# A change to a kernel

A Trainium2 kernel in raw Bass. Each change is traced through the code before it is run; then its result is given, and at the end why.

## The inputs

From the reference program:

~~~python
kernel_name = 'mk_adaln_d1_jaxref_r4_93bb07'
~~~

The reference program's inputs, by name, type and shape:

~~~text
L0_attn_x: float32 [4, 1024, 256]
L0_attn_Wq: float32 [256, 256]
L0_attn_Wk: float32 [256, 256]
L0_attn_Wv: float32 [256, 256]
L0_attn_Wo: float32 [256, 256]
L0_ffn_gate_w: float32 [16, 256]
L0_ffn_w_gate: float32 [16, 256, 128]
L0_ffn_w_up: float32 [16, 256, 128]
L0_ffn_w_down: float32 [16, 128, 256]
L0_ffn_ws_gate: float32 [256, 128]
L0_ffn_ws_up: float32 [256, 128]
L0_ffn_ws_down: float32 [128, 256]
L0_c: float32 [4, 256]
L0_wmod: float32 [256, 1536]
~~~

## The kernel

This version passes the check below. Parts that the changes do not touch are left out, as marked.

~~~python
from contextlib import ExitStack
import concourse.bass as bass
from concourse import mybir
ALU = mybir.AluOpType
ACT = mybir.ActivationFunctionType
AX = mybir.AxisListType
F32 = mybir.dt.float32
BF16 = mybir.dt.bfloat16
I32 = mybir.dt.int32
U32 = mybir.dt.uint32
ds = bass.ds
SP, PE = mybir.EngineType.SP, mybir.EngineType.PE
P = 128
MASKED = -1e30
EPS = 1e-5
SATURATED = 16.6355
UNROLL = 4
def bass_adaln_attention_moe(nc, x, wq, wk, wv, wo, gate_w, w_gate, w_up, w_down, ws_gate, ws_up,
                             ws_down, cond, w_mod, out):
    B, T, D = x.shape
    NE, _, M = w_gate.shape
    H, SINKS, WINDOW = 16, 4, 128
    DH = D // H
    SCALE = DH ** -0.5
    TOPK, ROUTE_SCALE = 2, 2.5
    C = D // P
    CH = H // C
    HG = H // 4
    TPB = T // P
    TILES = B * TPB
    GROUP = 4
    GPB = TPB // GROUP
    CAP = B * T // P + 1
    MAX_TILES = (B * T * TOPK - NE) // P + NE
    MAX_TILES += -MAX_TILES % UNROLL
    MIN_TILES = B * T * TOPK // P
    SURE = MIN_TILES + UNROLL
    SPARE = SURE + 2 * UNROLL - MIN_TILES
    TABLE = MAX_TILES + UNROLL
    ROWS = (NE * CAP + SPARE) * P
    NB = B * SINKS
    DA = DH + 1
    DX = D + 2
    NPAD = NE + SPARE
    HALVES = B * GPB
    SEG = HALVES * NE
    PER_HALF = GROUP * P * TOPK // P
    ROUND = 2.0 ** 23
    NR = NE + 2 * M
    assert WINDOW == P and D == 2 * P and M == P and H * SINKS == 64
    with ExitStack() as ctx:
        def sb(name, shape, dt=F32):
            return ctx.enter_context(nc.sbuf_tensor(name, shape, dt))
        def sem(name):
            return ctx.enter_context(nc.semaphore(name))
        slots = nc.dram_tensor("slots", (ROWS, DX), F32, kind="Internal").ap()
        ys = nc.dram_tensor("ys", (TOPK * B * T + NPAD * P, D), F32, kind="Internal").ap()
        mod_rows_out = nc.dram_tensor("mod_rows_out", (B, 4 * D), F32, kind="Internal").ap()
        bank = [ctx.enter_context(nc.psum_tensor(f"bank{i}", [P, 512], F32)) for i in range(8)]
# ... lines 60 to 89 left out
        w_gu = sb("w_gu", [P, NE * C * 2 * M])
        w_dn = sb("w_dn", [P, NE * D])
        w_now = sb("w_now", [P, 2, C, 2 * M])
# ... lines 93 to 99 left out
        GA, SB_, CB, GB = range(4)
        NORMED = slice(0, 2), slice(2, TPB - 1), slice(TPB - 1, TPB)
# ... lines 102 to 104 left out
        def norm_no(b, n):
            return norms.index(f"{n}{b}") + 1
        PT_BANK = 6, 6, 4, 6, 5
# ... lines 108 to 191 left out
        y_sb = pt_flat[:, 0:UNROLL * D].rearrange("p (k d) -> p k d", d=D)
        row_i = sb("row_i", [P, SURE + UNROLL], I32)
        PAIR = 2
        PAIRS = TILES // PAIR
        AHEAD = 2 * (HALVES - 2)
        got_mem = [h_flat[:, n * 1024:(n + 1) * 1024] for n in range(2)]
        got_mem += [wmod_flat[:, n * 1024:(n + 1) * 1024] for n in range(3)] + [pt_flat[:, 1024:2048]]
        RING = len(got_mem)
# ... lines 200 to 202 left out
        LAG = 2 * UNROLL
        def half_loaded(h):
            return (h + 1) * PER_HALF + NE
        def weigh_at(t):
            d, odd = divmod(t - half_loaded(0) - LAG - 2, 2)
            return d if d >= 0 and not odd and d < TILES else None
        KEEP = half_loaded(0) + 2 * LAG + UNROLL
        def first_bank(d):
            return bank[4] if d < HEAD else bank[d % 2]
        HEAD = sum(weigh_at(t) is not None for t in range(SURE))
# ... lines 213 to 225 left out
        S = {n: sem(n) for n in names}
# ... lines 227 to 234 left out
        def got_sem(p):
            if p < AHEAD + 2:
                return got_in[p % RING], 16 * PAIR * (p // RING + 1)
            return ld_x[p - AHEAD - 2], 16 + 16 * PAIR
        def got(d, n):
            return got_pair[d // PAIR][:, d % PAIR, n, :]
        def xcols(t):
            return xs[:, ds(t * D, D)]
        def mbc(b, kind, n=1):
            return mod_bc[:, ds(b * (4 * D) + kind * D, n * D)]
        class Chain:
            def __init__(self, eng, s, i=0, per=0, at=0):
                self.eng, self.s, self.i, self.per, self.n = eng, s, i, per, at
            def done(self, ins, alone=False):
                ins.then_inc(self.s, 1)
                self.n += 1
                wait = wait_apart if alone else type(self.eng).wait_ge
                wait(self.eng, self.s, self.i * self.per + self.n)
        def wait_apart(eng, s, value):
            eng.wait_ge(s, value)
            if not isinstance(value, int):
                eng.sem_inc(S["waited_apart"], 1)
        def row_col(t):
            return t if t < SURE - 1 else SURE + t % UNROLL
        def pad_rows(j):
            return pads[:, 2 * j:2 * j + DX]
        def pad_experts(eng, engine, first):
            rows = nc.values_load_multi_w_load_instructions(
                misc[0:1, first:first + NE // 2], (engine,), min_val=0, max_val=ROWS - P,
                skip_runtime_bounds_check_because="a count of at most all tokens, on its expert's first row")[1]
            for j, row in enumerate(rows):
                eng.dma_start(slots[ds(row, P), :], pad_rows(first + j)).then_inc(S["pad_dmas"], 16)
        def tile_count(eng):
            eng.wait_ge(S["tables"], 3)
            last4 = eng.value_load(misc[0:1, NE:NE + 1], min_val=SURE // UNROLL,
                                   max_val=MAX_TILES // UNROLL - 1)
            return last4, eng.snap(last4 + 1)
        def table(engine, first, n, top):
            return nc.values_load_multi_w_load_instructions(
                tab[0:1, ds(first, n)], (engine,), min_val=0, max_val=top,
                skip_runtime_bounds_check_because="the experts' numbers and tiles are clamped where the table is made")[1]
        block = ctx.enter_context(nc.Block())
        @block.sync
        def _(sp):
# ... lines 279 to 309 left out
            for n, w in enumerate((w_gate, w_up)):
                for c in range(C):
                    sp.dma_start(gu[:, :, c, n * M:(n + 1) * M],
                                 w[:, c * P:(c + 1) * P, :].rearrange("e p m -> p e m")).then_inc(S["ld_exp"], 16)
            sp.dma_start(w_dn[:].rearrange("p (e n) -> p e n", n=D),
                         w_down.rearrange("e p n -> p e n")).then_inc(S["ld_exp"], 16)
            sp.wait_ge(S["const"], N_CONST)
            for s in range(SPARE):
# ... lines 318 to 322 left out
            def load(row, k):
                sp.dma_start(xt[:, k, :], slots[ds(row, P), :]).then_inc(xt_in[k], 16)
            def load_rows(d):
                p, i = divmod(d, PAIR)
                sp.dma_start(got_pair[p][:, i], ys[d * TOPK * P:(d + 1) * TOPK * P, :]
                             .rearrange("(p n) d -> p n d", n=TOPK)).then_inc(got_sem(p)[0], 16)
            def save(t, n):
                sp.wait_ge(S["out_ready"], t + n)
                b, j = divmod(t, TPB)
                sp.dma_start(out[b, j * P:(j + n) * P, :].rearrange("(t p) d -> p t d", p=P),
                             xs[:, t * D:(t + n) * D].rearrange("p (t d) -> p t d", d=D)).then_inc(S["saved"], 16)
            def half_done(h):
                for k in range(UNROLL):
                    sp.wait_ge(y_out[k], half_loaded(h) // UNROLL * 16)
            loaded = kept = 0
            for t in range(SURE):
# ... lines 339 to 345 left out
                if n > 0:
                    sp.wait_ge(ex_tr_ps[k], n)
                    sp.wait_ge(row_ready[k], n)
                load(rows[k], k)
                if weigh_at(t + 1) is not None:
# ... lines 351 to 359 left out
            with sp.Fori(SURE // UNROLL, fours) as u:
                rows = table(SP, u * UNROLL + TABLE, UNROLL, ROWS - P)
                for k in range(UNROLL):
                    wait_apart(sp, ex_tr_ps[k], u)
                    wait_apart(sp, row_ready[k], u)
                    load(rows[k], k)
            for d in range(loaded, AHEAD * PAIR):
# ... lines 367 to 372 left out
            for k in range(UNROLL):
                wait_apart(sp, y_out[k], fours * 16)
                wait_apart(sp, xt_in[k], fours * 16)
            for d in range(AHEAD * PAIR, TILES):
                load_rows(d)
# ... lines 378 to 383 left out
        def _(pool):
# ... lines 385 to 426 left out
            c.done(pool.iota(pads[:, D::2], pattern=[[P, NPAD]], base=TOPK * B * T - 1, channel_multiplier=1,
                             allow_small_or_imprecise_dtypes=True))
            c.done(pool.memset(ones_row[:], 1.0))
            c.done(pool.iota(expert_no[:], pattern=[[1, NE]], base=0, channel_multiplier=0,
                             allow_small_or_imprecise_dtypes=True))
            c.done(pool.iota(expert_row[:], pattern=[[CAP * P, NE]], base=0, channel_multiplier=0,
                             allow_small_or_imprecise_dtypes=True))
            c.done(pool.iota(tile_no[:], pattern=[[0, 1]], base=0, channel_multiplier=1,
                             allow_small_or_imprecise_dtypes=True))
            c.done(pool.memset(seg_step[:], 1.0))
            c.done(pool.memset(seg_step[:, NE - 1:SEG - 1:NE], 1.0 - NE))
            assert c.n == N_CONST
            def rsqrt(b, n, r):
                pool.wait_ge(S["ln_veps"], norm_no(b, n))
                pool.tensor_tensor(rstd[:, r], veps[:, r], minus_half[:, r], ALU.pow).then_inc(S["ln_rstd"], 1)
            def scatter(j):
                for k in range(TOPK):
                    pool.indirect_dma_start(
                        out=slots, out_offset=bass.IndirectOffsetOnAxis(ap=slot_i[:, k, j:j + 1], axis=0),
                        in_=h_sb[:, j, :], in_offset=None).then_inc(scattered[j // 2], 16)
            def norms_ahead(b):
                pool.wait_ge(S["ln_veps"], norm_no(b, "a"))
                pool.tensor_tensor(at_rs[:, 1:2], at_rs[:, 0:1], minus_half[:, 0:1], ALU.pow)\
                    .then_inc(S["ln_rstd"], 1)
                rsqrt(b, 0, NORMED[0])
# ... lines 452 to 471 left out
                scatter(2)
                scatter(3)
            pool.wait_ge(S["slots_ready"], B * GPB)
            for j in range(GROUP, TPB):
                scatter(j)
            def put(col, k):
                pool.indirect_dma_start(out=ys, out_offset=bass.IndirectOffsetOnAxis(ap=row_i[:, col:col + 1], axis=0),
                                        in_=y_sb[:, k, :], in_offset=None).then_inc(y_out[k], 16)
            def add_out(d):
                pool.wait_ge(S["gated_ready"], d + 1)
                pool.tensor_tensor(xcols(d), xcols(d), got(d, 0), ALU.add).then_inc(S["out_ready"], 1)
            for t in range(SURE):
                pool.wait_ge(ex_y_sb[t % UNROLL], t // UNROLL + 1)
                put(row_col(t), t % UNROLL)
                d = weigh_at(t - 2)
                if d is not None:
                    add_out(d)
                if t == SURE - UNROLL:
                    last4, fours = tile_count(pool)
            with pool.Fori(SURE // UNROLL, fours) as u:
                n = pool.snap(u + 1)
                for k in range(UNROLL):
                    wait_apart(pool, ex_y_sb[k], n)
                    put(row_col(SURE + k), k)
            for d in range(sum(weigh_at(t - 2) is not None for t in range(SURE)), TILES):
                add_out(d)
        @block.scalar
        def _(act):
            copy = lambda o, i: act.activation(o, i, ACT.Copy)
            act.dma_start(wmod_sb[:], w_mod.rearrange("(c p) n -> p c n", p=P)).then_inc(S["ld_wmod"], 16)
            for b in range(B):
                act.dma_start(sm_q[b * SINKS:(b + 1) * SINKS, :], x[b, T - P - SINKS:T - P, :])\
                    .then_inc(S["ld_small"], 16)
            act.wait_ge(S["ld_cond"], 16)
            act.activation(cond_act[:], cond_in[:], ACT.Silu).then_inc(S["cond_ready"], 1)
            act.wait_ge(S["setup_t"], 1)
            copy(cond_t[:].rearrange("p c b -> p (c b)"), bank[0][:, 0:C * B]).then_inc(S["cond_ready"], 1)
            act.wait_ge(S["sm_gate_ps"], 1)
            copy(sm_ga[:], bank[6][0:NB, 0:D]).then_inc(S["sm_gate_sb"], 1)
            act.wait_ge(S["sm_sub"], 1)
            act.activation(sm_p[:], sm_p[:], ACT.Exp, scale=SCALE).then_inc(S["sm_exp"], 1)
            act.wait_ge(S["sm_ptp"], 1)
            copy(sm_pt[:].rearrange("p b n -> p (b n)"), bank[5][0:H * SINKS, 0:B * NB]).then_inc(S["sm_ptr"], 1)
            act.wait_ge(S["sm_otp"], 1)
            copy(sm_ot[:].rearrange("p c n -> p (c n)"), bank[7][:, 0:C * NB]).then_inc(S["sm_otr"], 1)
            act.wait_ge(S["const"], N_CONST)
            def tanh(b, j):
                act.wait_ge(S["gu_ps"], b * TPB + j)
                act.activation(sg[:, (j - 1) % UNROLL, :], bank[1][:, NE:NE + M], ACT.Tanh, scale=0.5)\
                    .then_inc(S["tanh_ready"], 1)
            def act_copy(b, j):
                act.wait_ge(S["aps_ready"], b * TPB + j - 1)
                copy(act_t[:, (j - 2) % UNROLL, :], bank[2][:, 0:P]).then_inc(S["act_t_sb"], 1)
            def h_copy(b, j):
                act.wait_ge(S["tr_ps"], b * TPB + j + 1)
                copy(ht[:, j % UNROLL, :, :].rearrange("p c n -> p (c n)"), bank[0][:, 0:D]).then_inc(S["tr_sb"], 1)
            def at_exp(b, g):
                act.wait_ge(S["at_sub"], b * (HG + 1) + g + 1)
                if g == HG:
                    act.activation(p_sink[:], p_sink[:], ACT.Exp, scale=SCALE).then_inc(S["at_exp"], 1)
                    return
                for i in range(4):
                    h = 4 * g + i
                    last = act.activation(p_win[:, h, :], bank[4 + g % 2][:, i * P:(i + 1) * P], ACT.Exp, scale=SCALE,
                                          bias=less_max[:, h:h + 1])
                last.then_inc(S["at_exp"], 1)
            def at_probs(b, g):
                act.wait_ge(S["at_pt"], b * (HG + 1) + g + 1)
                if g < HG:
                    copy(pt_win[:, 4 * g:4 * g + 4, :].rearrange("p h n -> p (h n)"), bank[PT_BANK[g]][:])\
                        .then_inc(S["at_pts"], 1)
                else:
                    copy(pt_sink[:], bank[PT_BANK[g]][0:H * SINKS, 0:P]).then_inc(S["at_pts"], 1)
            def second_keys(b, heads):
                for i in heads:
                    last = act.activation(kt_bd[:, 1, i, :], bank[4][:, 2 * P:3 * P], ACT.Copy,
                                          scale=own_rows[:, i:i + 1])
                if i == CH - 1:
                    last.then_inc(S["at_qs"], 1)
            for b in range(B):
                if b > 0:
                    tanh(b, 0)
                act.wait_ge(S["at_q"], b + 1)
                copy(qt[:].rearrange("p c n -> p (c n)"), bank[4][:, 0:D]).then_inc(S["at_qs"], 1)
                second_keys(b, range(0, 3))
                if b > 0:
# ... lines 558 to 560 left out
                act.wait_ge(S["at_v"], b + 1)
                copy(v_aug[:, :, 0:DH], bank[6][:, 0:D].rearrange("p (h s) -> p h s", s=DH))\
                    .then_inc(S["at_vs"], 1)
                tanh(b, 1)
# ... lines 565 to 587 left out
                act.wait_ge(S["at_ot"], b + 1)
                copy(o_t[:].rearrange("p c n -> p (c n)"), bank[6][:, 0:D]).then_inc(S["at_ots"], 1)
                act_copy(b, 5)
                h_copy(b, 5)
# ... lines 592 to 597 left out
            tanh(B, 0)
            act_copy(B, 0)
            act_copy(B, 1)
            act.wait_ge(S["tables"], 1)
            pad_experts(act, mybir.EngineType.Activation, NE // 2)
            act.activation(e_neg[:], val_all[:].rearrange("p k t -> p (k t)"), ACT.Exp, scale=-1.0)\
                .then_inc(S["e_ready"], 1)
            act.activation(silu_first[:], ones_row[0:1, 0:1], ACT.Silu)
            act.wait_ge(S["tables"], 2)
            def ex_h(k, n):
                act.wait_ge(ex_tr_ps[k], n)
                copy(ht[:, k, :, :].rearrange("p c n -> p (c n)"), bank[k % 2][:, 0:D]).then_inc(ex_ht[k], 1)
            def ex_weights(k, e):
                copy(w_now[:, k % 2, :, :], w_gu[:].rearrange("p (c n) -> p c n", c=C)[:, :, ds(e, 2 * M)])\
                    .then_inc(ex_w[k], 1)
            def ex_s(k, n):
                act.wait_ge(ex_gu_ps[k], n)
                act.activation(sg[:, k, :], bank[2 + k % 2][:, 0:P], ACT.Silu).then_inc(ex_silu[k], 1)
            def weigh(d):
                act.wait_ge(*got_sem(d // PAIR))
                if d > 0:
                    act.wait_ge(S["both_ready"], d if d < HEAD else d - 1)
                act.activation(first_bank(d)[:, 0:D], got(d, 0), ACT.Copy, scale=w_tok[:, d:d + 1])\
                    .then_inc(S["part_ready"], 1)
            act.wait_ge(S["ld_exp"], 16 * (2 * C + 1))
            ACTE = mybir.EngineType.Activation
            e = table(ACTE, 0, UNROLL, (NE - 1) * 2 * M)
            ex_weights(0, e[0])
            ex_h(0, 1)
            for t in range(SURE):
                k, n = t % UNROLL, t // UNROLL + 1
                if k == UNROLL - 1:
                    e = table(ACTE, t + 1, UNROLL, (NE - 1) * 2 * M)
                ex_weights((k + 1) % UNROLL, e[(k + 1) % UNROLL])
                if t < SURE - 1:
                    ex_h((k + 1) % UNROLL, n if k < UNROLL - 1 else n + 1)
                ex_s(k, n)
                d = weigh_at(t)
                if d is not None:
                    weigh(d)
                if t == SURE - UNROLL:
                    last4, fours = tile_count(act)
            with act.Fori(SURE // UNROLL, fours) as u:
                e = table(ACTE, u * UNROLL + 1, UNROLL, (NE - 1) * 2 * M)
                n = act.snap(u + 1)
                ex_h(0, n)
                for k in range(UNROLL - 1):
                    ex_weights(k + 1, e[k])
                    ex_h(k + 1, n)
                    ex_s(k, n)
                ex_weights(0, e[UNROLL - 1])
                ex_s(UNROLL - 1, n)
            for k in (UNROLL - 2, UNROLL - 1):
                wait_apart(act, ex_ht[k], fours)
            for d in range(HEAD, TILES):
                weigh(d)
        @block.tensor
        def _(pe):
            mm = nc.tensor.matmul
            def transpose(o, i):
                n = i.shape[0]
                return nc.tensor.transpose(o, i, ident[0:n, 0:n])
            def at_tr(b):
                pe.wait_ge(S["at_xn"], b + 1)
                for k in range(C):
                    last = transpose(bank[7][:, k * P:(k + 1) * P], at_xn_sb[:, k * P:(k + 1) * P])
                last.then_inc(S["at_xnt"], 1)
# ... lines 665 to 742 left out
            def at_qkv(b):
                pe.wait_ge(S["at_h"], b * C + C)
                for w, c, o, s in ((wk_sb, 0, bank[5][:, 0:P], "at_k"), (wq_sb, 0, bank[4][:, 0:P], None),
                                   (wq_sb, 1, bank[4][:, P:2 * P], None), (wk_sb, 1, bank[4][:, 2 * P:3 * P], "at_q")):
                    for k in range(C):
                        last = mm(o, w[:, k, c * P:(c + 1) * P], at_ht[:, k, :], start=(k == 0), stop=(k == C - 1))
                    if s:
                        last.then_inc(S[s], 1)
                for k in range(C):
                    last = mm(bank[6][:, 0:D], at_ht[:, k, :], wv_sb[:, k, :], start=(k == 0), stop=(k == C - 1))
                last.then_inc(S["at_v"], 1)
            def at_sinks(b):
                pe.wait_ge(S["at_qs"], b * 2 + 1)
                for c in range(C):
                    last = mm(bank[7][:, c * CH * SINKS:(c + 1) * CH * SINKS], qt[:, c, :],
                              sink_kt[:, c, :, ds(b * SINKS, SINKS)], start=True, stop=True)
                last.then_inc(S["at_log"], 1)
            def at_logits(b, g):
                o = bank[4 + g % 2][:]
                if g >= 2:
                    pe.wait_ge(S["at_exp"], b * (HG + 1) + g - 1)
                if g == 0:
                    pe.wait_ge(S["at_ks"], b + 1)
                    pe.wait_ge(S["at_qs"], b * 2 + 2)
                mm(o, ident_b[:], causal_b[:].unsqueeze(1).to_broadcast([P, 4, P]), start=True, stop=False,
                   skip_group_check=True)
                c, i = divmod(4 * g, CH)
                mm(o, qt[:, c, :], kt_bd[:, c, i:i + 4, :].rearrange("p i n -> p (i n)"), start=False, stop=True,
                   skip_group_check=True).then_inc(S["at_log"], 1)
            def at_probs_t(b, g):
                (wait_apart if g == HG else type(pe).wait_ge)(pe, S["at_exp"], b * (HG + 1) + g + 1)
                if g in (1, 3):
                    pe.wait_ge(S["at_pts"], b * (HG + 1) + (g + 1) // 2)
                if g == HG:
                    transpose(bank[PT_BANK[g]][0:H * SINKS, 0:P], p_sink[:].rearrange("q h k -> q (h k)"))\
                        .then_inc(S["at_pt"], 1)
                    return
                for i in range(4):
                    last = transpose(bank[PT_BANK[g]][:, i * P:(i + 1) * P], p_win[:, 4 * g + i, :])
                last.then_inc(S["at_pt"], 1)
            def at_values(b):
                wait_apart(pe, S["at_pts"], b * (HG + 1) + HG + 1)
                mm(bank[7][:, 0:H * DA], pt_sink[:], sink_v[:, ds(b * (H * DA), H * DA)], start=True, stop=False,
                   skip_group_check=True)
                for h in range(H):
                    last = mm(bank[7][:, h * DA:(h + 1) * DA], pt_win[:, h, :], v_aug[:, h, :], start=False,
                              stop=(h == H - 1), skip_group_check=True)
                last.then_inc(S["at_o"], 1)
            def at_out_t(b):
                pe.wait_ge(S["at_on"], b + 1)
                for k in range(C):
                    last = transpose(bank[6][:, k * P:(k + 1) * P],
                                     o_n[:].rearrange("q h s -> q (h s)")[:, k * P:(k + 1) * P])
                last.then_inc(S["at_ot"], 1)
            def at_project(b):
                pe.wait_ge(S["at_ots"], b + 1)
                for k in range(C):
                    last = mm(bank[5][:, 0:D], o_t[:, k, :], wo_sb[:, k, :], start=(k == 0), stop=(k == C - 1))
                last.then_inc(S["at_out"], 1)
            def tr(b, j):
                pe.wait_ge(S["h_ready"], b * TPB + j + 1)
                for k in range(C):
                    last = transpose(bank[0][:, k * P:(k + 1) * P], h_sb[:, j, k * P:(k + 1) * P])
                last.then_inc(S["tr_ps"], 1)
            def gate_up(b, j, first=False):
                pe.wait_ge(S["tr_sb"], b * TPB + j)
                if not first or j >= 2:
                    pe.wait_ge(S["act_ready"], b * TPB + j - 1)
                    pe.wait_ge(S["lg_ready"], b * TPB + j - 1)
                for k in range(C):
                    last = mm(bank[1][:, 0:NR], ht[:, (j - 1) % UNROLL, k, :], w_route[:, k, :],
                              start=(k == 0), stop=(k == C - 1))
                last.then_inc(S["gu_ps"], 1)
            def act_tr(b, j, first=False):
                pe.wait_ge(S["act_ready"], b * TPB + j - 1)
                if not first or j >= 3:
                    pe.wait_ge(S["act_t_sb"], b * TPB + j - 2)
                transpose(bank[2][:, 0:P], act_sb[:, (j - 2) % UNROLL, :]).then_inc(S["aps_ready"], 1)
            def down(b, j, first=False):
                pe.wait_ge(S["act_t_sb"], b * TPB + j - 2)
                if j == 3:
                    pe.wait_ge(S["wsd_ready"], b + 1)
                if not first or j >= 4:
                    pe.wait_ge(S["y_added"], b * TPB + j - 3)
                if j == 2 or j == GROUP + 2:
                    pe.wait_ge(S["rank_read"], b * GPB + j // GROUP)
                mm(bank[3][:, 0:D], act_t[:, (j - 3) % UNROLL, :], wsd_gated[:], start=True, stop=True)\
                    .then_inc(S["y_ps"], 1)
# ... lines 831 to 909 left out
            pe.wait_ge(S["rt_ch"], RT_CH * GPB * B - AFTER_COUNTED)
            mm(bank[0][:, 0:SEG], ones_b[:], counted_b[:, 1:, :].rearrange("p l e -> p (l e)"), start=True, stop=True)\
                .then_inc(S["cnt_ps"], 1)
            pe.wait_ge(S["seg_ready"], 1)
            mm(bank[4][:, 0:2 * P], ones_b[:], seg_diag[:].rearrange("p n t -> p (n t)"), start=True, stop=True)\
                .then_inc(S["seg_ps"], 1)
            down(B, 2)
            pe.wait_ge(S["tables"], 2)
            pe.wait_ge(S["ld_exp"], 16 * (2 * C + 1))
            def ex_tr(k, n):
                pe.wait_ge(xt_in[k], n * 16)
                for c in range(C):
                    last = transpose(bank[k % 2][:, c * P:(c + 1) * P], xt[:, k, c * P:(c + 1) * P])
                last.then_inc(ex_tr_ps[k], 1)
            def ex_gu(k, n):
                pe.wait_ge(ex_ht[k], n)
                for half in range(2):
                    for c in range(C):
                        last = mm(bank[2 + k % 2][:, half * P:(half + 1) * P],
                                  w_now[:, k % 2, c, half * M:(half + 1) * M],
                                  ht[:, k, c, :], start=(c == 0), stop=(c == C - 1))
                last.then_inc(ex_gu_ps[k], 1)
            def ex_dn(k, e, n):
                pe.wait_ge(ex_act_sb[k], n)
                mm(bank[6 + k % 2][:, 0:D], act_t[:, k, :], w_dn[:, ds(e, D)], start=True, stop=True)\
                    .then_inc(ex_y_ps[k], 1)
            e = table(PE, 0, UNROLL, (NE - 1) * 2 * M)
            ex_tr(0, 1)
            for t in range(SURE):
                k, n = t % UNROLL, t // UNROLL + 1
                if t < SURE - 1:
                    ex_tr((k + 1) % UNROLL, n if k < UNROLL - 1 else n + 1)
                if t == 1:
                    pe.wait_ge(S["y_added"], TILES)
                ex_gu(k, n)
                if t >= 1:
                    ex_dn((k - 1) % UNROLL, e[(k - 1) % UNROLL], n if k >= 1 else n - 1)
                if k == 0 and t > 0:
                    e = table(PE, t, UNROLL, (NE - 1) * 2 * M)
                if t == SURE - UNROLL:
                    last4, fours = tile_count(pe)
            with pe.Fori(SURE // UNROLL, fours) as u:
                e = table(PE, u * UNROLL - 1, UNROLL + 1, (NE - 1) * 2 * M)
                n = pe.snap(u + 1)
                ex_tr(0, n)
                ex_dn(UNROLL - 1, e[0], u)
                for k in range(UNROLL):
                    if k < UNROLL - 1:
                        ex_tr(k + 1, n)
                    ex_gu(k, n)
                    if k >= 1:
                        ex_dn(k - 1, e[k], n)
            e = table(PE, last4 * UNROLL + UNROLL - 1, 1, (NE - 1) * 2 * M)
            ex_dn(UNROLL - 1, e[0], fours)
        @block.vector
        def _(dve):
# ... lines 966 to 968 left out
            def at_norm(b, at):
                at.done(v.bn_stats(at_stats[:], xcols(b * TPB + TPB - 1)), alone=True)
                at.done(v.bn_aggr(at_mv[:], at_stats[:]))
                v.tensor_scalar(at_rs[:, 0:1], at_mv[:, 1:2], EPS, None, ALU.add).then_inc(S["ln_veps"], 1)
            def at_xn(b):
                dve.wait_ge(S["ln_rstd"], norm_no(b, "a"))
                v.tensor_scalar(at_xn_sb[:], xcols(b * TPB + TPB - 1), at_mv[:, 0:1], at_rs[:, 1:2], ALU.subtract,
                                ALU.mult).then_inc(S["at_xn"], 1)
            def at_modulate(b):
                dve.wait_ge(S["at_xnt"], b + 1)
                for k in range(C):
                    v.tensor_scalar(at_ht[:, k, :], bank[7][:, k * P:(k + 1) * P],
                                    mod_col[:, ds(b + (C + k) * B, 1)], mod_col[:, ds(b + k * B, 1)],
                                    ALU.mult, ALU.add).then_inc(S["at_h"], 1)
            def at_keys(b):
                dve.wait_ge(S["at_k"], b + 1)
                v.tensor_tensor(kt_bd[:, 0, :, :], bank[5][:, 0:P].unsqueeze(1).to_broadcast([P, CH, P]),
                                own_rows[:].unsqueeze(2).to_broadcast([P, CH, P]), ALU.mult).then_inc(S["at_ks"], 1)
            def at_sink_max(b, at):
                dve.wait_ge(S["at_log"], b * (HG + 1) + 1)
                at.done(v.tensor_reduce(m_sink[:], ls, AX.X, ALU.max))
            def at_less_max(b, g, at):
                dve.wait_ge(S["at_log"], b * (HG + 1) + g + 2)
                hs = slice(4 * g, 4 * g + 4)
                at.done(v.tensor_reduce(m_win[:, hs], lws[g], AX.X, ALU.max))
                at.done(v.tensor_tensor(m_all[:, hs], m_win[:, hs], m_sink[:, hs], ALU.max))
                v.tensor_scalar(less_max[:, hs], m_all[:, hs], -SCALE, None, ALU.mult).then_inc(S["at_sub"], 1)
            def at_sinks_less_max(b):
                v.tensor_tensor(p_sink[:], ls, m_all[:].unsqueeze(2).to_broadcast([P, H, SINKS]), ALU.subtract)\
                    .then_inc(S["at_sub"], 1)
            def at_normalise(b, at):
                dve.wait_ge(S["at_o"], b + 1)
                ob = bank[7][:, 0:H * DA].rearrange("q (h s) -> q h s", h=H)
                at.done(v.reciprocal(rden[:], ob[:, :, DH]))
                v.tensor_tensor(o_n[:], ob[:, :, 0:DH], rden[:].unsqueeze(2).to_broadcast([P, H, DH]), ALU.mult)\
                    .then_inc(S["at_on"], 1)
            def at_add(b, at):
                dve.wait_ge(S["at_out"], b + 1)
                at.done(v.tensor_tensor(o_g[:], bank[5][:, 0:D], mbc(b, GA), ALU.mult))
                tail = xcols(b * TPB + TPB - 1)
                v.tensor_tensor(tail, tail, o_g[:], ALU.add).then_inc(S["at_x"], 1)
            def norm_stats(b, n, ln):
                r = range(TPB)[NORMED[n]]
                for j in r:
                    v.bn_stats(st[:, j, :], xcols(b * TPB + j)).then_inc(S["ln_ch"], 1)
                    ln.n += 1
                dve.wait_ge(S["ln_ch"], ln.n)
                for j in r:
                    v.bn_aggr(mv[:, j, :], st[:, j, :]).then_inc(S["ln_ch"], 1)
                    ln.n += 1
                dve.wait_ge(S["ln_ch"], ln.n)
                v.tensor_scalar(veps[:, NORMED[n]], mv[:, NORMED[n], 1], EPS, None, ALU.add)\
                    .then_inc(S["ln_veps"], 1)
            def h_tile(b, j, first):
                dve.wait_ge(S["ln_rstd"], norm_no(b, 0 if j < 2 else 1 if j < TPB - 1 else 2))
                v.scalar_tensor_tensor(centred[:, j % 2, :], xcols(b * TPB + j), mv[:, j, 0:1], mbc(b, CB),
                                       ALU.subtract, ALU.mult).then_inc(S["h_cent"], 1)
                if not first:
                    dve.wait_ge(scattered[j // 2], b * (2 * 16 * TOPK))
                wait_apart(dve, S["h_cent"], b * TPB + j + 1)
                v.scalar_tensor_tensor(h_sb[:, j, 0:D], centred[:, j % 2, :], rstd[:, j:j + 1], mbc(b, SB_),
                                       ALU.mult, ALU.add).then_inc(S["h_ready"], 1)
            def activation(b, j):
                k = (j - 1) % TPB
                dve.wait_ge(S["tanh_ready"], b * TPB + j)
                v.scalar_tensor_tensor(act_sb[:, k % UNROLL, :], sg[:, k % UNROLL, :], 1.0, bank[1][:, NE + M:NR],
                                       ALU.add, ALU.mult).then_inc(S["act_ch"], 1)
                v.tensor_scalar(logit[:, k, :], bank[1][:, 0:NE], SATURATED, None, ALU.min)\
                    .then_inc(S["lg_ready"], 1)
                wait_apart(dve, S["act_ch"], b * TPB + j)
                v.scalar_tensor_tensor(act_sb[:, k % UNROLL, :], bank[1][:, NE:NE + M], 0.5,
                                       act_sb[:, k % UNROLL, :], ALU.mult, ALU.mult).then_inc(S["act_ready"], 1)
                wait_apart(dve, S["lg_ready"], b * TPB + j)
                v.max(top_v[:, k, :], logit[:, k, :]).then_inc(S["top_ch"], 1)
                wait_apart(dve, S["top_ch"], b * (2 * TPB) + 2 * j - 1)
                v.max_index(top_i[:, k, :], top_v[:, k, :], logit[:, k, :]).then_inc(S["top_ch"], 1)
            def add_y(b, j):
                dve.wait_ge(S["y_ps"], b * TPB + j - 2)
                x = xcols(b * TPB + j - 3)
                v.tensor_tensor(x, x, bank[3][:, 0:D], ALU.add).then_inc(S["y_added"], 1)
# ... lines 1049 to 1071 left out
                def count():
                    rt.done(v.tensor_tensor(counted_b[:, half + 1, :], counted_b[:, half, :], mask_sum[:], ALU.add))
# ... lines 1074 to 1082 left out
            def placed(b, j, rt):
                g = 1 if j == 1 else 0
                dve.wait_ge(S["rank_read"], b * GPB + 1 - g)
                for n in range(TOPK):
                    rt.done(v.tensor_tensor(at_place[:, n, :, :], place[:], hot[:, n, :, :], ALU.mult))
                rt.done(v.tensor_reduce(slot_f[:], at_place[:], AX.X, ALU.add))
                r = slice(g * GROUP, (g + 1) * GROUP)
                v.tensor_copy(slot_i[:, :, r], slot_f[:]).then_inc(S["slots_ready"], 1)
# ... lines 1091 to 1093 left out
            ch.done(v.bn_aggr(sm_mv[:], sm_stats[:]))
            v.tensor_scalar(sm_rstd[:, 0:1], sm_mv[:, 1:2], EPS, None, ALU.add).then_inc(S["sm_veps"], 1)
            dve.wait_ge(S["sm_rs"], 1)
            v.tensor_scalar(sm_xn, sm_in, sm_mv[:, 0:1], sm_rstd[:, 1:2], ALU.subtract, ALU.mult)\
# ... lines 1098 to 1251 left out
            tb.done(v.tensor_scalar(seg_c, bank[0][:, 0:SEG], 1.0 / P, (P - 1) / (2.0 * P), ALU.mult, ALU.add))
            tb.done(v.tensor_scalar(seg_c, seg_c, ROUND, None, ALU.add))
            tb.done(v.tensor_scalar(seg_k[:, NE:], seg_c, -ROUND, None, ALU.add))
            tb.done(v.tensor_tensor(seg_n, seg_k[:, NE:], seg_k[:, 0:SEG], ALU.subtract))
            tb.done(v.tensor_tensor_scan(seg_end, ones_row[:], seg_n, 0.0, ALU.mult, ALU.add))
            v.tensor_scalar(seg_at[:, SEG:], seg_end[:, SEG - 1:], -1.0, None, ALU.mult).then_inc(S["tb"], 1)
            tb.n += 1
            tb.done(v.tensor_tensor(seg_at[:, 0:SEG], seg_k[:, NE:], seg_end, ALU.subtract))
# ... lines 1260 to 1276 left out
            tb.done(v.scalar_tensor_tensor(seg_n[0:1, 0:TABLE], tile_e[0:1, :], float(CAP),
                                           bank[4][0:1, P:P + TABLE], ALU.mult, ALU.add))
            v.tensor_scalar(tab[:, TABLE:2 * TABLE], seg_n[0:1, 0:TABLE], float(P), None, ALU.mult)\
                .then_inc(S["tables"], 1)
            add_y(B, 1)
            add_y(B, 2)
            tb.done(v.tensor_scalar(n_fours[:, 0:1], seg_end[0:1, SEG - 1:], 1.0 / UNROLL, -2.5 / UNROLL, ALU.mult,
                                    ALU.add))
            tb.done(v.tensor_scalar(n_fours[:, 1:2], n_fours[:, 0:1], ROUND, None, ALU.add))
            v.tensor_scalar(misc[:, NE:NE + 1], n_fours[:, 1:2], -ROUND, float(SURE // UNROLL), ALU.add, ALU.max)\
                .then_inc(S["tables"], 1)
            def token_weights():
                dve.wait_ge(S["e_ready"], 1)
                sc = score[:].rearrange("p k t -> p (k t)")
                tb.done(v.tensor_scalar(e_neg[:], e_neg[:], 1.0, None, ALU.add))
                tb.done(v.reciprocal(sc, e_neg[:]))
                tb.done(v.tensor_tensor(total[:], score[:, 0, :], score[:, 1, :], ALU.add))
                tb.done(v.tensor_scalar(total[:], total[:], 1e-20, None, ALU.add))
                tb.done(v.reciprocal(total[:], total[:]))
                for n in range(TOPK):
                    tb.done(v.scalar_tensor_tensor(w_tok[:, n * TILES:(n + 1) * TILES], score[:, n, :], ROUTE_SCALE,
                                                  total[:], ALU.mult, ALU.mult))
            def ex_act(k, n):
                dve.wait_ge(ex_silu[k], n)
                v.tensor_tensor(act_t[:, k, :], bank[2 + k % 2][:, P:2 * P], sg[:, k, :], ALU.mult)\
                    .then_inc(ex_act_sb[k], 1)
            def ex_y(k, n, stored):
                dve.wait_ge(ex_y_ps[k], n)
                if stored is not None:
                    dve.wait_ge(y_out[k], stored * 16)
                v.tensor_copy(y_sb[:, k, :], bank[6 + k % 2][:, 0:D]).then_inc(ex_y_sb[k], 1)
            def rows(t, col, k, n):
                dve.wait_ge(xt_in[k], n * 16)
                v.scalar_tensor_tensor(row_i[:, col:col + 1], xt[:, k, D + 1:DX], tile_e[:, ds(t, 1)],
                                       xt[:, k, D:D + 1], ALU.not_equal, ALU.add).then_inc(row_ready[k], 1)
            def both(d):
                dve.wait_ge(S["part_ready"], d + 1)
                v.scalar_tensor_tensor(bank[5][:, d % 2 * D:(d % 2 + 1) * D], got(d, 1), w_tok[:, d + TILES:d + TILES + 1],
                                       first_bank(d)[:, 0:D], ALU.mult, ALU.add).then_inc(S["both_ready"], 1)
            def gated(d):
                dve.wait_ge(S["both_ready"], d + 1)
                v.tensor_tensor(got(d, 0), bank[5][:, d % 2 * D:(d % 2 + 1) * D], mbc(d // TPB, GB), ALU.mult)\
                    .then_inc(S["gated_ready"], 1)
            for t in range(SURE):
                k, n = t % UNROLL, t // UNROLL + 1
                if t < SURE - 1:
                    rows(t, row_col(t), k, n)
                if t >= 2:
                    ex_y((t - 2) % UNROLL, (t - 2) // UNROLL + 1, (t - 2) // UNROLL if t - 2 >= UNROLL else None)
                ex_act(k, n)
                if weigh_at(t) is not None:
                    both(weigh_at(t))
                if weigh_at(t - 1) is not None:
                    gated(weigh_at(t - 1))
                if t == UNROLL:
                    token_weights()
                if t == SURE - UNROLL:
                    last4, fours = tile_count(dve)
            with dve.Fori(SURE // UNROLL, fours) as u:
                n = dve.snap(u + 1)
                for k in range(UNROLL):
                    ex_y((k - 2) % UNROLL, n if k >= 2 else u, u if k >= 2 else u - 1)
                    ex_act(k, n)
                    before = (k - 1) % UNROLL
                    wait_apart(dve, y_out[before], (u if k > 0 else u - 1) * 16)
                    rows(u * UNROLL + k - 1, row_col(SURE + before), before, n if k > 0 else u)
            ex_y(UNROLL - 2, fours, last4)
            wait_apart(dve, y_out[UNROLL - 1], last4 * 16)
            rows(last4 * UNROLL + UNROLL - 1, row_col(SURE + UNROLL - 1), UNROLL - 1, fours)
            ex_y(UNROLL - 1, fours, last4)
            for d in range(HEAD, TILES):
                both(d)
                gated(d)
N_CONST = 32
RT_CH = 11
AFTER_COUNTED = 3
_INS = ["L0_attn_x", "L0_attn_Wq", "L0_attn_Wk", "L0_attn_Wv", "L0_attn_Wo", "L0_ffn_gate_w", "L0_ffn_w_gate",
        "L0_ffn_w_up", "L0_ffn_w_down", "L0_ffn_ws_gate", "L0_ffn_ws_up", "L0_ffn_ws_down", "L0_c", "L0_wmod"]
_OUTS = [((4, 1024, 256), "float32")]
def kernel(**inputs):
    import numpy as _np
    import concourse.bacc as _bacc
    from concourse import mybir as _mybir
    from concourse.bass_utils import run_bass_kernel_spmd as _run
    nc = _bacc.Bacc("TRN2", target_bir_lowering=False, num_devices=1)
    arrays, args = {}, []
    for name in _INS:
        a = _np.ascontiguousarray(inputs[name])
        arrays[f"in_{name}_dram"] = a
        args.append(nc.dram_tensor(f"in_{name}_dram", a.shape, _mybir.dt.from_np(a.dtype), kind="ExternalInput").ap())
    for i, (shape, dtype) in enumerate(_OUTS):
        dt = _mybir.dt.from_np(_np.dtype(dtype))
        args.append(nc.dram_tensor(f"out_{i}_dram", shape, dt, kind="ExternalOutput").ap())
# ... lines 1370 to 1374 left out
~~~

## The check

Each version is built for the chip and then run in the instruction-level simulator with its race detector on. The run must end, and the outputs must be finite and agree with the reference within bounds. A version can fail by a data race, a semaphore race, a deadlock, NaN or inf, wrong values, a read of memory that it has not written, or a refusal by the build. The simulator fills memory that was never written with NaN and refuses most reads of bytes that still belong to an earlier tile.

## Change 1, to the kernel above

~~~diff
--- before.py
+++ after.py
@@ -607,9 +607,11 @@
             def ex_h(k, n):
                 act.wait_ge(ex_tr_ps[k], n)
                 copy(ht[:, k, :, :].rearrange("p c n -> p (c n)"), bank[k % 2][:, 0:D]).then_inc(ex_ht[k], 1)
-            def ex_weights(k, e):
-                copy(w_now[:, k % 2, :, :], w_gu[:].rearrange("p (c n) -> p c n", c=C)[:, :, ds(e, 2 * M)])\
-                    .then_inc(ex_w[k], 1)
+            def ex_y(k, n, stored):
+                act.wait_ge(ex_y_ps[k], n)
+                if stored is not None:
+                    act.wait_ge(y_out[k], stored * 16)
+                copy(y_sb[:, k, :], bank[6 + k % 2][:, 0:D]).then_inc(ex_y_sb[k], 1)
             def ex_s(k, n):
                 act.wait_ge(ex_gu_ps[k], n)
                 act.activation(sg[:, k, :], bank[2 + k % 2][:, 0:P], ACT.Silu).then_inc(ex_silu[k], 1)
@@ -619,34 +621,28 @@
                     act.wait_ge(S["both_ready"], d if d < HEAD else d - 1)
                 act.activation(first_bank(d)[:, 0:D], got(d, 0), ACT.Copy, scale=w_tok[:, d:d + 1])\
                     .then_inc(S["part_ready"], 1)
-            act.wait_ge(S["ld_exp"], 16 * (2 * C + 1))
-            ACTE = mybir.EngineType.Activation
-            e = table(ACTE, 0, UNROLL, (NE - 1) * 2 * M)
-            ex_weights(0, e[0])
             ex_h(0, 1)
             for t in range(SURE):
                 k, n = t % UNROLL, t // UNROLL + 1
-                if k == UNROLL - 1:
-                    e = table(ACTE, t + 1, UNROLL, (NE - 1) * 2 * M)
-                ex_weights((k + 1) % UNROLL, e[(k + 1) % UNROLL])
                 if t < SURE - 1:
                     ex_h((k + 1) % UNROLL, n if k < UNROLL - 1 else n + 1)
                 ex_s(k, n)
+                if t >= 1:
+                    ex_y((t - 1) % UNROLL, (t - 1) // UNROLL + 1, (t - 1) // UNROLL if t > UNROLL else None)
                 d = weigh_at(t)
                 if d is not None:
                     weigh(d)
                 if t == SURE - UNROLL:
                     last4, fours = tile_count(act)
             with act.Fori(SURE // UNROLL, fours) as u:
-                e = table(ACTE, u * UNROLL + 1, UNROLL, (NE - 1) * 2 * M)
                 n = act.snap(u + 1)
                 ex_h(0, n)
-                for k in range(UNROLL - 1):
-                    ex_weights(k + 1, e[k])
-                    ex_h(k + 1, n)
+                for k in range(UNROLL):
+                    if k < UNROLL - 1:
+                        ex_h(k + 1, n)
                     ex_s(k, n)
-                ex_weights(0, e[UNROLL - 1])
-                ex_s(UNROLL - 1, n)
+                    ex_y((k - 1) % UNROLL, n if k >= 1 else u, u if k >= 1 else u - 1)
+            ex_y(UNROLL - 1, fours, last4)
             for k in (UNROLL - 2, UNROLL - 1):
                 wait_apart(act, ex_ht[k], fours)
             for d in range(HEAD, TILES):
@@ -923,14 +919,17 @@
                 last.then_inc(ex_tr_ps[k], 1)
             def ex_gu(k, n):
                 pe.wait_ge(ex_ht[k], n)
+                pe.wait_ge(ex_w[k], n)
                 for half in range(2):
                     for c in range(C):
                         last = mm(bank[2 + k % 2][:, half * P:(half + 1) * P],
                                   w_now[:, k % 2, c, half * M:(half + 1) * M],
                                   ht[:, k, c, :], start=(c == 0), stop=(c == C - 1))
                 last.then_inc(ex_gu_ps[k], 1)
-            def ex_dn(k, e, n):
+            def ex_dn(k, e, n, twice=True):
                 pe.wait_ge(ex_act_sb[k], n)
+                if twice:
+                    pe.wait_ge(ex_y_sb[(k - 2) % UNROLL], n if k >= 2 else n - 1)
                 mm(bank[6 + k % 2][:, 0:D], act_t[:, k, :], w_dn[:, ds(e, D)], start=True, stop=True)\
                     .then_inc(ex_y_ps[k], 1)
             e = table(PE, 0, UNROLL, (NE - 1) * 2 * M)
@@ -943,7 +942,7 @@
                     pe.wait_ge(S["y_added"], TILES)
                 ex_gu(k, n)
                 if t >= 1:
-                    ex_dn((k - 1) % UNROLL, e[(k - 1) % UNROLL], n if k >= 1 else n - 1)
+                    ex_dn((k - 1) % UNROLL, e[(k - 1) % UNROLL], n if k >= 1 else n - 1, t >= 3)
                 if k == 0 and t > 0:
                     e = table(PE, t, UNROLL, (NE - 1) * 2 * M)
                 if t == SURE - UNROLL:
@@ -1300,11 +1299,11 @@
                 dve.wait_ge(ex_silu[k], n)
                 v.tensor_tensor(act_t[:, k, :], bank[2 + k % 2][:, P:2 * P], sg[:, k, :], ALU.mult)\
                     .then_inc(ex_act_sb[k], 1)
-            def ex_y(k, n, stored):
-                dve.wait_ge(ex_y_ps[k], n)
-                if stored is not None:
-                    dve.wait_ge(y_out[k], stored * 16)
-                v.tensor_copy(y_sb[:, k, :], bank[6 + k % 2][:, 0:D]).then_inc(ex_y_sb[k], 1)
+            def ex_weights(k, e, n):
+                if n is not None:
+                    dve.wait_ge(ex_gu_ps[(k - 2) % UNROLL], n)
+                v.tensor_copy(w_now[:, k % 2, :, :], w_gu[:].rearrange("p (c n) -> p c n", c=C)[:, :, ds(e, 2 * M)])\
+                    .then_inc(ex_w[k], 1)
             def rows(t, col, k, n):
                 dve.wait_ge(xt_in[k], n * 16)
                 v.scalar_tensor_tensor(row_i[:, col:col + 1], xt[:, k, D + 1:DX], tile_e[:, ds(t, 1)],
@@ -1317,13 +1316,19 @@
                 dve.wait_ge(S["both_ready"], d + 1)
                 v.tensor_tensor(got(d, 0), bank[5][:, d % 2 * D:(d % 2 + 1) * D], mbc(d // TPB, GB), ALU.mult)\
                     .then_inc(S["gated_ready"], 1)
+            DVEE = mybir.EngineType.DVE
+            dve.wait_ge(S["ld_exp"], 16 * (2 * C + 1))
+            e = table(DVEE, 0, UNROLL, (NE - 1) * 2 * M)
+            ex_weights(0, e[0], None)
+            ex_weights(1, e[1], None)
             for t in range(SURE):
                 k, n = t % UNROLL, t // UNROLL + 1
                 if t < SURE - 1:
                     rows(t, row_col(t), k, n)
-                if t >= 2:
-                    ex_y((t - 2) % UNROLL, (t - 2) // UNROLL + 1, (t - 2) // UNROLL if t - 2 >= UNROLL else None)
                 ex_act(k, n)
+                if k == 2:
+                    e = table(DVEE, t + 2, UNROLL, (NE - 1) * 2 * M)
+                ex_weights((k + 2) % UNROLL, e[(k + 2) % UNROLL], n)
                 if weigh_at(t) is not None:
                     both(weigh_at(t))
                 if weigh_at(t - 1) is not None:
@@ -1333,17 +1338,16 @@
                 if t == SURE - UNROLL:
                     last4, fours = tile_count(dve)
             with dve.Fori(SURE // UNROLL, fours) as u:
+                e = table(DVEE, u * UNROLL + 2, UNROLL, (NE - 1) * 2 * M)
                 n = dve.snap(u + 1)
                 for k in range(UNROLL):
-                    ex_y((k - 2) % UNROLL, n if k >= 2 else u, u if k >= 2 else u - 1)
                     ex_act(k, n)
+                    ex_weights((k + 2) % UNROLL, e[k], n)
                     before = (k - 1) % UNROLL
                     wait_apart(dve, y_out[before], (u if k > 0 else u - 1) * 16)
                     rows(u * UNROLL + k - 1, row_col(SURE + before), before, n if k > 0 else u)
-            ex_y(UNROLL - 2, fours, last4)
             wait_apart(dve, y_out[UNROLL - 1], last4 * 16)
             rows(last4 * UNROLL + UNROLL - 1, row_col(SURE + UNROLL - 1), UNROLL - 1, fours)
-            ex_y(UNROLL - 1, fours, last4)
             for d in range(HEAD, TILES):
                 both(d)
                 gated(d)
~~~

### Trace

1. Inventory, in diff order.
- ACT: `ex_weights` leaves and `ex_y` arrives (reads bank 6/7, writes `y_sb[:, k]`, waits `ex_y_ps` and `y_out`, increments `ex_y_sb`).
- ACT loops: the `ld_exp` wait and the `table` loads go; `ex_y` of tile t-1 follows `ex_s` of tile t, and one `ex_y` follows the loop.
- PE: `ex_gu` gains a wait on `ex_w[k]`; `ex_dn` gains a wait on `ex_y_sb[(k - 2) % UNROLL]`, skipped for t < 3.
- DVE: `ex_y` leaves and `ex_weights(k, e, n)` arrives (reads `w_gu`, writes `w_now[:, k % 2]`, waits `ex_gu_ps`, increments `ex_w`).
- DVE loops: the `ld_exp` wait and `table` loads arrive; the `ex_y` calls in the loop and after it go, while `rows` keeps its place.

2. Sizes. B·T = 4096, so MIN_TILES = 64, SURE = 68, and SURE // UNROLL = 17. `misc[NE]` is a maximum with 17.0, so `last4` ≥ 17 and `fours` ≥ 18. Each `Fori(17, fours)` runs at least once.

3. Which expert does `ex_weights` copy? Before the loop, e holds tiles 0..3, and slots 0 and 1 are filled. t=0 takes e[2], t=1 takes e[3]. At t=2 the table is reloaded from 4: e[0] is tile 4, and t=3 takes tile 5. At t=66 it loads 68..71 and copies 68; t=67 copies 69. Loop u=17 loads 70..73, and k=0 copies 70. The last trip reaches index 4·fours+1 ≤ MAX_TILES+1, inside TABLE = MAX_TILES+4. The sequence is right.

4. Is `tab` complete when DVE first loads it? Its second half is written just before `tables` reaches 2. Afterwards `tb.done` waits for the two later `n_fours` instructions on the same engine. VectorE is a strict FIFO by the Trainium skill's TensorE page, so those completions stand behind the write. The writer of the first half is left out, but a `seg_n` instruction that is waited for comes between. No fault is visible.

5. `w_now` reuse. Writing tile t+2 waits `ex_gu_ps[k] >= n`, tile t's matmuls, the last reader of that half. PE reads tile t only after `ex_w[k] >= n`: tile 0 sees 1, tile 4 needs `ex_w[0]` = 2, given at t=2; tile 68 needs 18, given at t=66. Both directions are ordered. The load of `w_gu` is covered by DVE's own `ld_exp` wait.

6. Banks 6 and 7. `ex_dn` of tile s overwrites what ACT's `ex_y` of tile s-2 reads. Tile 2 (issued at t=3) waits `ex_y_sb[0] >= 1`; tile 4 waits `ex_y_sb[2] >= 1`; tile 68 waits `ex_y_sb[2] >= 17`, which tile 66 gives. The final `ex_dn(3, ..., fours)` waits `ex_y_sb[1] >= fours`. These match. ScalarE may read PSUM, and `y_sb` is in SBUF.

7. Could the new waits close a cycle? ACT's `ex_y(t-1)` needs `ex_dn(t-1)`, which PE issues, except at k = 0 of the dynamic loop, after `ex_gu(t)`. That needs `ex_ht` of t, issued earlier on ACT, and `ex_w` from DVE trip t-2. `ex_dn(t-1)` needs `ex_act` of t-1 and `ex_y` of t-3, both earlier. No cycle appears.

8. `act_t` and `sg` after DVE's `ex_y_ps` wait is gone. `ex_act(t)` waits `ex_silu`, from `ex_s(t)`, which waits `ex_gu_ps` of t. PE issued `ex_dn(t-4)` before that, and MATMULs complete in program order. `act_t[:, k]` is therefore free. `sg[:, k]` is free because PE's `ex_dn(t-2)` waited `ex_act_sb`.

9. `y_sb` reuse on ACT. Tile 4 waits `y_out[0] >= 16`; tile 67, in loop trip u=17, waits `y_out[3] >= 256`, sixteen earlier stores. Tile 68 waits `y_out[0] >= 272`. The counts are exact.

10. What else did the old `ex_y_sb` increment promise? Pool runs `pool.wait_ge(ex_y_sb[t % UNROLL], ...)` and then `put(row_col(t), ...)`, whose offsets are `row_i[:, col:col + 1]`. DVE's `rows` writes that column, and Pool never waits `row_ready`. Formerly `ex_y` stood on DVE after `rows`, so its increment covered the column. Does the ACT increment still cover it?

11. Static tiles 0..66: DVE issues `rows(t)`, then `ex_act(t)`; `ex_act_sb` leads to `ex_dn(t)`, `ex_y_ps`, ACT's `ex_y(t)` and `ex_y_sb`. The chain carries `rows(t)` along, so these tiles are ordered.

12. Tile 67: `if t < SURE - 1` skips `rows(67)` in the static loop. It is issued at u=17, k=0, as `rows(u * UNROLL + k - 1, row_col(SURE + before), before, ...)` with before = 3, column SURE+3 = 71. On DVE it follows `ex_act(68)`, `ex_weights(70)` and the `y_out[3] >= 256` wait.
ACT in the same trip does `ex_s(68)`, then `ex_y(3, 17, 16)`. That needs `ex_y_ps[3] >= 17`, resting on `ex_act(67)`, issued before `rows(67)`. Nothing leads from `rows(67)` to this `ex_y`.
Pool's static t=67 waits `ex_y_sb[3] >= 17`, then reads column `row_col(67)` = 71.
The DVE write and the Pool DMA's offset read have no order between them.

13. Could another wait close it? Pool's `add_out` waits concern `gated_ready` of earlier output tiles, from static DVE trips ahead of `rows(67)`. `tile_count` waits only `tables`. SP waits `row_ready`, but only gates the `xt` loads: the reload of slot 3 for tile 71 is after tile 67's transpose and does not feed tile 67's result. No edge appears.

14. The same holds in every dynamic trip: `rows(4u+k-1)` comes after `ex_act(4u+k)`, whereas ACT's `ex_y(4u+k-1)` depends only on `ex_act(4u+k-1)`. After the loop, DVE's last `rows(last4 * UNROLL + 3, ...)` stands beside ACT's `ex_y(UNROLL - 1, fours, last4)`, also unordered. A stale column would scatter to old rows, but the missing order exists whatever the timing.

15. Forecast. The weight rotation, bank reuse and store counts hold. The lost order between DVE's `rows` and Pool's `put` on `row_i` is present in every run from tile 67, since the dynamic loop always runs. Wrong rows or an unwritten column 71 depend on timing; DVE may well finish before the indirect DMA fetches its offsets. The race detector should report a data race on `row_i` first.

Verdict before the run: it fails with a data race (chance of passing: 5 in 100).

### Result

The version failed with a data race.

~~~text
RaceCondition: Single-core race (core 0)
WRITE(row_i) without proper synchronization with prior op READ(row_i) that updates y_out3 to 272, but this WRITE only waited on y_out3 >= 256.
Prior Instruction I-1627 :  PL DMACopy out=[dt.float32@ys_set:[[256, 11776], [1, 256]]] in=[dt.float32@pt_win_set+768:[[2048, 128], [1, 256]], dt.int32@row_i_set+71:[[72, 128], [1, 1]], R[Pool_last_index_1625]] queue=qPoolDynamic mode=Copy oob_is_err=True cce_op=AluOpType.bypass single_packet=False ant_dge_precooked=False  update:S[y_out3]+=16
Current Instruction I-7159 : DVE TensorScalarPtr out=[dt.int32@row_i_set+71:[[72, 128], [1, 1]]] in=[dt.float32@p_win_set+1031:[[2048, 128], [1, 1]], dt.float32@tile_e_set:R[DVE_tmp_7164][[84, 128], [1, 1]], dt.float32@p_win_set+1030:[[2048, 128], [1, 1]]] op0=AluOpType.not_equal reverse0=False op1=AluOpType.add reverse1=False apply_transpose=False is_tensor_scalar_addr=False is_scalar_tensor_tensor=True is_tensor_tensor_scan=False negate_second_output=False  update:S[row_ready3]++1
~~~

## Trying a fix

Steps 12 to 14 found it. READ I-1627 is Pool's put of tile 67, column 71, raising y_out3 to 272; WRITE I-7159 is DVE's rows(67), which waited 256. Only Pool reads the column, so Pool must wait for row_ready, in both loops.

~~~diff
--- before.py
+++ after.py
@@ -483,4 +483,5 @@
             for t in range(SURE):
                 pool.wait_ge(ex_y_sb[t % UNROLL], t // UNROLL + 1)
+                pool.wait_ge(row_ready[t % UNROLL], t // UNROLL + 1)
                 put(row_col(t), t % UNROLL)
                 d = weigh_at(t - 2)
@@ -493,4 +494,5 @@
                 for k in range(UNROLL):
                     wait_apart(pool, ex_y_sb[k], n)
+                    wait_apart(pool, row_ready[k], n)
                     put(row_col(SURE + k), k)
             for d in range(sum(weigh_at(t - 2) is not None for t in range(SURE)), TILES):
~~~

Tile 67 now waits for row_ready3 of 17, given by rows(67); that write needs only y_out3 of 256, from earlier stores, so no cycle closes. The last store waits for fours, which the rows call after the loop supplies. The put's increment to 272 also falls behind DVE's wait. Later increments of row_ready follow counted ones through SP's loads. The remaining risk is a hidden second fault among the moved copies or in the left-out lines. Chance of passing: 88 in 100.

The patched version passed the check.

The pass confirms that the two `row_ready` waits order `put` after `rows` in the simulator; the patched version was not run on a chip. The static wait adds no new order for tiles 0 to 66. For tile 67 and the dynamic tiles it orders each `put` after its own tile's `rows`, as the passing kernel did through `ex_y`. The forecast's "needs only y_out3 of 256" is false: that `rows` also waits `xt_in[3]` for 17 · 16 = 272. The hunks were not tested singly.

## Why change 1 failed

The rule that decides the case, that engines meet only through semaphores, is the Trainium skill's overview page. In the passing kernel DVE issued `rows` for tile 67 at k = 0 and `ex_y` for that tile at k = 1, so the increment of `ex_y_sb[3]` covered the column. A chip would be harmed whenever the DMA takes its offsets before DVE writes them: tile 67 would scatter to wrong rows (not run).

The trace in hindsight. The trace reached the real cause. Steps 10, 12 and 13 decided it, and they hold.

Step 15 left the timing open; in this run the detector names the put's read as the prior access, so the order it thought might save the kernel did not occur.

Step 4 rested partly on a left-out writer of the first half of `tab`. The patched version's pass leaves the weight rotation, the bank 6 and 7 waits and the `y_sb` counts of steps 3 to 9 unobjected in the simulator; it settles nothing about a chip.

To carry over. When a producer moves to another engine, list every other write that its semaphore increment covered by program order on the old engine, and check that some chain of waits still orders each before the consumer's use, above all where a loop issues that write one tile later than the static code does.
